# A change to a kernel

A Trainium2 kernel in raw Bass. Each change is traced through the code before it is run; then its result is given, and at the end why.

## The inputs

From the reference program:

~~~python
kernel_name = 'mk_conv_seq_d2_conv_nchw1024_r4_e644af'
~~~

The reference program's inputs, by name, type and shape:

~~~text
x: float32 [4, 256, 16, 16]
L0_conv_w1: float32 [64, 256, 1, 1]
L0_conv_gn1_scale: float32 [64]
L0_conv_gn1_bias: float32 [64]
L0_conv_w_off: float32 [27, 64, 3, 3]
L0_conv_b_off: float32 [27]
L0_conv_w2: float32 [64, 64, 3, 3]
L0_conv_gn2_scale: float32 [64]
L0_conv_gn2_bias: float32 [64]
L0_conv_w3: float32 [256, 64, 1, 1]
L0_conv_gn3_scale: float32 [256]
L0_conv_gn3_bias: float32 [256]
L1_conv_w1: float32 [64, 256, 1, 1]
L1_conv_peg_w: float32 [64, 1, 3, 3]
L1_conv_peg_b: float32 [64]
L1_conv_w2: float32 [64, 64, 3, 3]
L1_conv_w3: float32 [256, 64, 1, 1]
L1_conv_bn1_g: float32 [64]
L1_conv_bn1_b: float32 [64]
L1_conv_bn1_m: float32 [64]
L1_conv_bn1_v: float32 [64]
L1_conv_bn2_g: float32 [64]
L1_conv_bn2_b: float32 [64]
L1_conv_bn2_m: float32 [64]
L1_conv_bn2_v: float32 [64]
L1_conv_bn3_g: float32 [256]
L1_conv_bn3_b: float32 [256]
L1_conv_bn3_m: float32 [256]
L1_conv_bn3_v: float32 [256]
~~~

## The kernel

This version passes the check below. Parts that the changes do not touch are left out, as marked.

~~~python
from contextlib import ExitStack
import concourse.bass as bass
from concourse import mybir
P = 128
B, C, H, W = 4, 256, 16, 16
HALVES = 2
B2 = B // HALVES
N = H * W
CB = 64
TAPS = 9
OFF = 3 * TAPS
OFF_ROWS = 32
CH = C // P
PIX = B2 * N
NQ = N // P
T = B2 * NQ
ROWS_Q = H // NQ
PER_SLOT = 3
SLOT_OF = (1, 2, 0)
IDLE_FIRST = 3
TURNS = TAPS // PER_SLOT
TAPS_A = 5
BANK = 512
V_MAIN = BANK // CB
UNITS = T * HALVES
WHOLE = UNITS - HALVES
THIRDS = tuple((i, j) for i in range(WHOLE) for j in range(TURNS)) + tuple(
    (WHOLE + h, j) for j in range(TURNS) for h in range(HALVES))
def third_after(t, k):
    return THIRDS.index((HALVES * t + 1, k // PER_SLOT)) + 1
def products_before(i, j):
    return i + 1 if i < WHOLE else WHOLE + HALVES * j + i - WHOLE + 1
HP, WP = H + 2, W + 2
EPS = 1e-5
QMAX = float(2 ** 15 - 1)
LEAST_MAX = 1e-12
ROUND = 1.5 * 2.0 ** 23
SQRT2 = 1.4142135623730951
LEAST_POWER = 2.0 ** -14
F32 = mybir.dt.float32
BF16 = mybir.dt.bfloat16
I32 = mybir.dt.int32
U8 = mybir.dt.uint8
I8 = mybir.dt.int8
ALU = mybir.AluOpType
ACT = mybir.ActivationFunctionType
AX_X = mybir.AxisListType.X
(V_GN1S, V_GN1B, V_GN2S, V_GN2B, V_GN3S, V_GN3B, V_PEGB, V_BOFF, V_BNG, V_BNB, V_BNM, V_BNV) = (
    0, 1, 2, 3, 4, 8, 12, 13, 14, 18, 22, 26)
V_COLS = 30
Q_W1, Q_PEG, Q_W2, Q_W3 = 0, CH * CB, CH * CB + TAPS, CH * CB + TAPS + TAPS * CB
Q_COLS = Q_W3 + C
C_FOLD, C_COORD, C_ID, C_AVG8, C_DEV8 = 0, CB, CB + H, CB + H + P, CB + H + 2 * P
C_COLS = C_DEV8 + P
PIECES = ((0, 0, 0, 2), (0, 1, 0, 2), (1, 0, 0, 2), (1, 1, 0, 2))
IDLE = (7, 2, 3, 4, 8, 5, 1, 7, 7, 5, 0, 6, 0, 6, 0, 2, 0, 3)
def build(nc, x, first, pairs, consts, woff, grid, w2, w3, wq, out):
    with ExitStack() as ctx:
        def sb(name, shape, dt=F32):
            return ctx.enter_context(nc.sbuf_tensor(name, shape, dt))
        def ps(name, shape):
            return ctx.enter_context(nc.psum_tensor(name, shape, F32))
        def sem(name):
            return ctx.enter_context(nc.semaphore(name))
# ... lines 65 to 79 left out
        w3_sb = sb("w3_sb", [P, HALVES, C])
        wq_sb = sb("wq_sb", [P, Q_COLS])
        wq_mag = sb("wq_mag", [P, Q_COLS])
        wq_sign = sb("wq_sign", [P, Q_COLS])
        wqb = sb("wqb", [P, Q_COLS], BF16)
# ... lines 85 to 93 left out
        v_sb = sb("v_sb", [P, B, NQ, TAPS, CB])
        feat2 = sb("feat2", [P, B2, N])
        spent = [g_cols[0][h][:].rearrange("p k n -> p (k n)") for h in range(HALVES)]
        SIZE = CH * PIX * HALVES
        def pieces(t):
            return t.rearrange("p (c b h n) -> p c b h n", c=CH, b=B2, h=HALVES)
        y0 = pieces(spent[0][:, 0:SIZE])
        act = sb("act", [P, B2, N])
        quot, res = (pieces(g_cols[1][h][:].rearrange("p k n -> p (k n)")[:, 0:SIZE]) for h in range(HALVES))
        n1_hi, n1_lo = (pieces(spent[1][:, SIZE // 2 * i:SIZE // 2 * (i + 1)].bitcast(BF16)) for i in range(2))
        pads = [sb(f"pad{i}", [P, B2, HALVES, HP, WP], BF16) for i in range(2)]
        n4 = sb("n4", [P, B2, HALVES, N], BF16)
        raw = sb("raw", [P, B2, N])
        zeros = sb("zeros", [P, BANK], BF16)
        tiny_sb = sb("tiny_sb", [P, 1])
        zero_sb = sb("zero_sb", [P, 1])
        one_sb = sb("one_sb", [P, 1])
        eps_sb = sb("eps_sb", [P, 1])
        stats = sb("stats", [P, B2, 4, 6])
        mv = sb("mv", [P, B2, 4, 2])
        var = sb("var", [P, B2, 4])
        dev_sb = sb("dev_sb", [P, B2, 4])
        std = sb("std", [P, B2, 4])
        rstd = sb("rstd", [P, B2, 4])
        gn_scale = sb("gn_scale", [P, B2, 4])
        mean_gamma = sb("mean_gamma", [P, B2, 4])
        gn_bias = sb("gn_bias", [P, B2, 4])
# ... lines 121 to 132 left out
        bn_mul = sb("bn_mul", [P, 4])
        slot = [ps(f"slot{i}", [P, 2 * BANK]) for i in range(3)]
        acc = [ps(f"acc{b2}", [P, BANK]) for b2 in range(B2)]
        small = [slot[2][:, BANK * b2:BANK * b2 + BANK] for b2 in range(B2)]
        first_in, pairs_in, consts_in, woff_in, grid_in, w2_in, w3_in, wq_in, stored = (
            sem(n) for n in ("first_in", "pairs_in", "consts_in", "woff_in", "grid_in", "w2_in", "w3_in", "wq_in", "stored"))
# ... lines 139 to 149 left out
        std_ready = sem("std_ready")
# ... lines 151 to 153 left out
        om_done = sem("om_done")
        om_ready = sem("om_ready")
        om_rest_ready = sem("om_rest_ready")
# ... lines 157 to 165 left out
        v_ready = sem("v_ready")
# ... lines 167 to 172 left out
        norm3_ready = sem("norm3_ready")
        half_read = sem("half_read")
        sign_ready = sem("sign_ready")
        wq_ready = sem("wq_ready")
        placed = sem("placed")
# ... lines 178 to 186 left out
        sum_ready = sem("sum_ready")
        half_ready = sem("half_ready")
        res_ready = sem("res_ready")
        chain = sem("dve_chain")
        block = ctx.enter_context(nc.Block())
        def window(tile, b2, k):
            dy, dx = k // 3, k % 3
            return tile[:, b2, dy:dy + H, dx:dx + W]
        def inner(tile, b2):
            return tile[:, b2, 1:1 + H, 1:1 + W]
        def image(t):
            return t.rearrange("p (y x) -> p y x", y=H)
        def sums_of(n, b2):
            return acc[0][:, N:N + 8] if n == 3 else small[b2][:, 0:8]
        def rows(h):
            return slice(CB * h, CB * h + CB)
        def flat(t):
            return t.rearrange("p h n -> p (h n)")
        x_v = x.rearrange("(h b) (c p) n -> b c p h n", h=HALVES, c=CH)
        out_v = out.rearrange("(h b) (c p) n -> b c p h n", h=HALVES, c=CH)
        @block.sync
        def _(sp):
            sp.dma_start(first_sb[:], first).then_inc(first_in, 16)
            sp.dma_start(x_sb[:, 1, 0], x_v[0, 1]).then_inc(x_in[0][1], 16)
            sp.dma_start(pairs_sb[:], pairs).then_inc(pairs_in, 16)
# ... lines 212 to 216 left out
            sp.dma_start(w2_sb[:], w2).then_inc(w2_in, 16)
            sp.dma_start(wq_sb[:], wq).then_inc(wq_in, 16)
            sp.dma_start(w3_sb[:], w3).then_inc(w3_in, 16)
            for i, (c, b2, h, n) in enumerate(PIECES):
                sp.wait_ge(res_ready, i + 1)
# ... lines 222 to 226 left out
        def _(pool):
            nc.gpsimd.memset(feat[:], 0.0).then_inc(pads_zero, 1)
            for t in pads:
                nc.gpsimd.memset(t[:], 0.0).then_inc(pads_zero, 1)
            for b2 in range(B2):
                pool.wait_ge(feat_ready, b2 + 1)
                nc.gpsimd.tensor_copy(image(feat_flat[:, N * b2:N * b2 + N]), inner(feat, b2)).then_inc(flat_ready, 1)
            pool.wait_ge(wq_ready, 1)
            nc.gpsimd.tensor_tensor(
                pegq[:], fold.unsqueeze(1).to_broadcast([P, TAPS, CB]),
                wqb[:, Q_PEG:Q_PEG + TAPS].unsqueeze(2).to_broadcast([P, TAPS, CB]), ALU.mult).then_inc(placed, 1)
        @block.tensor
        def _(pe):
            def idle(n, bank):
                for _ in range(n):
                    nc.tensor.matmul(bank, zeros[:, 0:P], zeros[:], start=True, stop=True)
            spare = slot[1][:, BANK:2 * BANK]
            pe.wait_ge(zeros_ready, 1)
            idle(IDLE[0], spare)
            def conv1(b2):
                for c in range(CH):
                    pe.wait_ge(x_in[b2][c], 16)
                    for h in range(HALVES):
                        mm = nc.tensor.matmul(acc[b2][rows(h), 0:N], w1_sb[:, c, :], x_sb[:, c, b2, h, :],
                                              start=(c == 0), stop=(c == CH - 1))
                mm.then_inc(conv1_done, 1)
            def pair_sums(n, b2):
                pe.wait_ge(mv_ready, n)
                nc.tensor.matmul(sums_of(n, b2)[:, 0:2], avg2, mv[:, b2, 0, :], start=True, stop=True)
                nc.tensor.matmul(sums_of(n, b2)[:, 4:5], dev2, mv[:, b2, 0, 0:1], start=True, stop=True
                                 ).then_inc(sums_done, 1)
            pe.wait_ge(first_in, 16)
            conv1(0)
            idle(IDLE[1], spare)
            pe.wait_ge(pairs_in, 16)
            pair_sums(1, 0)
            conv1(1)
            idle(IDLE[2], spare)
            pair_sums(2, 1)
            def om_step(b2, s):
                for p in range(2):
                    k = s + TAPS_A * p
                    if k < TAPS:
                        mm = nc.tensor.matmul(slot[0][CB * p:CB * p + CB, BANK * b2:BANK * b2 + N],
                                              woff_sb[:, k, :], window(feat, b2, k), start=(s == 0),
                                              stop=(k in (TAPS_A - 1, TAPS - 1)))
                return mm
            def om_turn(b2):
                pe.wait_ge(om_ready, b2 + 1)
                pe.wait_ge(om_rest_ready, b2 + 1)
                for q in range(NQ):
                    at = N * b2 + P * q
                    mm = nc.tensor.matmul(slot[1][:, BANK * b2 + CB * q:BANK * b2 + CB * q + CB],
                                          om_sb[:, at:at + P], fold, start=True, stop=True)
                mm.then_inc(omt_done, 1)
            pe.wait_ge(woff_in, 16)
            for b2 in range(B2):
                pe.wait_ge(feat_ready, b2 + 1)
                for s in range(TAPS_A):
                    mm = om_step(b2, s)
                    if b2 == 1 and s == 1:
                        pe.wait_ge(consts_in, 16)
                        om_turn(0)
                mm.then_inc(om_done, 1)
            v_banks = [small[0], small[1], acc[0][:], acc[1][:]]
            pe.wait_ge(w2_in, 16)
            def make_v(i):
                b2, q, h = i // 4, i // 2 % 2, i % 2
                pe.wait_ge(flat_ready, b2 + 1)
                if i >= 4:
                    pe.wait_ge(v_ready, i - 3)
                at = N * b2 + P * q
                lhs = feat_flat[rows(h), at:at + P]
                nc.tensor.matmul(v_banks[i % 4], lhs, w2_sb[rows(h), 0:BANK], start=True, stop=True
                                 ).then_inc(v_done, 1)
            def make_last_v(i):
                b2, q, h = i // 4, i // 2 % 2, i % 2
                at = BANK * h + CB * (i // 2)
                return nc.tensor.matmul(slot[0][:, at:at + CB], feat_flat[rows(h), N * b2 + P * q:N * b2 + P * q + P],
                                        w2_sb[rows(h), BANK:TAPS * CB], start=True, stop=True)
            make_v(0)
            make_v(1)
            om_turn(1)
            make_last_v(0)
            make_last_v(1)
            for i in range(2, 2 * T):
                make_v(i)
                mm = make_last_v(i)
            mm.then_inc(v_done, 1)
            def turn(n):
                i, j = THIRDS[n]
                pe.wait_ge(g_ready, products_before(i, j))
                if n < TURNS:
                    pe.wait_ge(v_ready, (1, 6, 2 * T + 1)[n])
                else:
                    pe.wait_ge(g_copied, n - TURNS + 1)
                for k in range(PER_SLOT * j, PER_SLOT * j + PER_SLOT):
                    for q in range(NQ):
                        at = CB * (NQ * (k - PER_SLOT * j) + q)
                        for r in range(HALVES):
                            mm = nc.tensor.transpose(
                                slot[SLOT_OF[n % TURNS]][:, BANK * r + at:BANK * r + at + CB],
                                g_rows[i % 3][rows(r), k, ROWS_Q * q:ROWS_Q * q + ROWS_Q, :],
                                ident[rows(r), CB * r:CB * r + CB])
                mm.then_inc(turned, 1)
            def sample(t, first_tap, last_tap):
                b2, at = t // NQ, P * (t % NQ)
                for k in range(first_tap, last_tap + 1):
                    pe.wait_ge(g_copied, third_after(t, k))
                    for q in range(NQ):
                        for h in range(HALVES):
                            mm = nc.tensor.matmul(
                                acc[b2][rows(h), at:at + P], v_sb[:, B2 * h + b2, q, k, :],
                                g_cols[t][h][:, NQ * k + q, :],
                                start=(k == 0 and q == 0), stop=(k == TAPS - 1 and q == NQ - 1))
                return mm
            def turns(first, last):
                for n in range(first, last + 1):
                    turn(n)
            turns(0, 5)
            idle(IDLE_FIRST, acc[1][:])
            sample(0, 0, 4)
            turns(6, 8)
            sample(0, 5, 6)
            turns(9, 11)
            sample(0, 7, 8)
            sample(1, 0, 3)
            turns(12, 14)
            sample(1, 4, 6)
            turns(15, 17)
            sample(1, 7, 8).then_inc(sampled, 1)
            sample(2, 0, 3)
            turns(18, 20)
            pair_sums(3, 0)
            sample(2, 4, 6)
            turns(21, 23)
            sample(2, 7, 8)
            sample(3, 0, 1)
            def conv3(b2):
                pe.wait_ge(feat2_ready, b2 + 1)
                for c in range(CH):
                    for h in range(HALVES):
                        mm = nc.tensor.matmul(slot[c][:, BANK * b2 + N * h:BANK * b2 + N * h + N],
                                              w3_sb[:, h, P * c:P * c + P], feat2[:, b2, :],
                                              start=True, stop=True)
                    mm.then_inc(conv3_done, 1)
            def eight_means(b2):
                pe.wait_ge(mv_ready, 4 + 2 * b2)
                nc.tensor.matmul(small[b2][:, 8:12], avg8, mv[:, b2, :, 0], start=True, stop=True)
                nc.tensor.matmul(small[b2][:, 12:16], dev8, mv[:, b2, :, 0], start=True, stop=True
                                 ).then_inc(sums_done, 1)
                nc.tensor.matmul(acc[0][:, 0:4], avg8, mv[:, b2, :, 1], start=True, stop=False,
                                 skip_group_check=True)
            def eight_vars(b2):
                pe.wait_ge(sq_ready, b2 + 1)
                nc.tensor.matmul(acc[0][:, 0:4], avg8, dev_sb[:, b2, :], start=False, stop=True,
                                 skip_group_check=True
                                 ).then_inc(sq_done, 1)
            def spread_max(n, b2):
                biased = n >= 3
                if biased:
                    pe.wait_ge(raw_ready, B2 * (n - 3) + b2 + 1)
                else:
                    pe.wait_ge(max_ready, B2 * (n - 1) + b2 + 1)
                nc.tensor.matmul(small[b2][:, P:2 * P], mx[:, n, b2:b2 + 1].to_broadcast([P, P]), ident,
                                 start=not biased, stop=True, is_transpose=not biased,
                                 skip_group_check=True).then_inc(max_spread, 1)
            def spread_bias(n, b2):
                nc.tensor.matmul(small[b2][:, P:2 * P], bn_off[:, n - 3:n - 2].to_broadcast([P, P]), ident,
                                 start=True, stop=False, skip_group_check=True)
            pe.wait_ge(w3_in, 16)
            pe.wait_ge(g_copied, len(THIRDS))
            conv3(0)
            sample(3, 2, 5)
            eight_means(0)
            sample(3, 6, 7)
            eight_vars(0)
            sample(3, 8, 8).then_inc(sampled, 1)
            idle(IDLE[3], spare)
            pair_sums(5, 1)
            idle(IDLE[4], spare)
            conv3(1)
            spread_max(1, 0)
            idle(IDLE[5], acc[1][:])
            eight_means(1)
            idle(IDLE[6], acc[1][:])
            eight_vars(1)
            idle(IDLE[7], acc[1][:])
            spread_max(1, 1)
            idle(IDLE[8], spare)
            for b2 in range(B2):
                for part, ready in ((n1_lo, lo_ready), (n1_hi, hi_ready)):
                    if part is n1_hi or b2 == 1:
                        idle(IDLE[14 + (part is n1_hi) + 2 * b2 - 1], spare)
                    for c in range(CH):
                        pe.wait_ge(ready, CH * b2 + c + 1)
                        for h in range(HALVES):
                            mm = nc.tensor.matmul(acc[b2][rows(h), 0:N], wqb[:, Q_W1 + CB * c:Q_W1 + CB * c + CB],
                                                  part[:, c, b2, h, :], start=(part is n1_lo and c == 0),
                                                  stop=(part is n1_hi and c == CH - 1))
                mm.then_inc(qconv_done, 1)
                if b2 == 1:
                    spread_max(2, 0)
                    idle(IDLE[17], spare)
                    spread_max(2, 1)
            idle(IDLE[9], spare)
            def parts_ready(n, b2):
                pe.wait_ge(lo_ready, CH * B2 + HALVES * (B2 * (n - 2) + b2 + 1))
                pe.wait_ge(hi_ready, CH * B2 + HALVES * (B2 * (n - 2) + b2 + 1))
            def window_conv(weights, pad, n):
                for b2 in range(B2):
                    parts_ready(n, b2)
                    for k in range(TAPS):
                        for h in range(HALVES):
                            mm = nc.tensor.matmul(acc[b2][rows(h), 0:N], weights(k), window(pad[:, b2], h, k),
                                                  start=(k == 0), stop=(k == TAPS - 1))
                    mm.then_inc(qconv_done, 1)
                for b2 in range(B2):
                    spread_bias(n + 1, b2)
# ... lines 446 to 448 left out
                idle(IDLE[11 + 2 * (n - 2)], spare)
            pe.wait_ge(placed, 1)
            window_conv(lambda k: pegq[:, k, :], pads[0], 2)
            window_conv(lambda k: wqb[:, Q_W2 + CB * k:Q_W2 + CB * k + CB], pads[1], 3)
            for c in range(CH):
                for b2 in range(B2):
                    parts_ready(4, b2)
                    nc.tensor.matmul(slot[c][:, BANK * b2:BANK * b2 + BANK], wqb[:, Q_W3 + P * c:Q_W3 + P * c + P],
                                     flat(n4[:, b2]), start=True, stop=True).then_inc(qconv_done, 1)
        @block.scalar
        def _(a):
            a.dma_start(x_sb[:, 0, 0], x_v[0, 0]).then_inc(x_in[0][0], 16)
            nc.scalar.preload_act_table(ACT.Sqrt)
            a.wait_ge(bn_var_ready, 1)
            nc.scalar.activation(bn_std[:], bn_std[:], ACT.Sqrt).then_inc(bn_std_ready, 1)
            def root(done, b2):
                a.wait_ge(var_ready, done)
                nc.scalar.activation(std[:, b2, 0:1], var[:, b2, 0:1], ACT.Sqrt, bias=eps_sb[:, 0:1]
                                     ).then_inc(std_ready, 1)
            def normalise(done, b2, dst, src, ready):
                a.wait_ge(gn_ready, 2 * done)
                nc.scalar.activation(dst, src, ACT.Relu, bias=gn_bias[:, b2, 0:1], scale=gn_scale[:, b2, 0:1]
                                     ).then_inc(ready, 1)
# ... lines 472 to 476 left out
            def copy_om_rest(b2):
                a.wait_ge(om_done, b2 + 1)
                nc.scalar.activation(om_sb[CB:P, N * b2:N * b2 + N], slot[0][CB:P, BANK * b2:BANK * b2 + N],
                                     ACT.Copy).then_inc(om_rest_ready, 1)
            def make_mask(b2):
                a.wait_ge(omt_ready, b2 + 1)
                nc.scalar.activation(mask[:, b2], omt_sb[:, b2, :, :, 2 * TAPS:OFF], ACT.Sigmoid
                                     ).then_inc(mask_ready, 1)
            def copy_omt(b2):
                a.wait_ge(omt_done, b2 + 1)
                nc.scalar.activation(omt_sb[:, b2].rearrange("p q h o -> p (q h o)"),
                                     slot[1][:, BANK * b2:BANK * b2 + NQ * CB], ACT.Copy).then_inc(omt_ready, 1)
                make_mask(b2)
            def distance(t):
                a.wait_ge(diff_ready, t - 1)
                v = hats[:, t].rearrange("p h a k y -> p (h a k y)")
                nc.scalar.activation(v, v, ACT.Abs).then_inc(abs_ready, 1)
                a.wait_ge(abs_ready, t - 1)
                nc.scalar.activation(v, v, ACT.Relu, bias=one_sb[:, 0:1], scale=-1.0).then_inc(relu1_ready, 1)
            v_banks = [small[0], small[1], acc[0][:], acc[1][:]]
            def copy_v(i):
                b2, q, h = i // 4, i // 2 % 2, i % 2
                a.wait_ge(v_done, i + 1)
                nc.scalar.activation(v_sb[:, B2 * h + b2, q, 0:V_MAIN, :].rearrange("p k o -> p (k o)"),
                                     v_banks[i % 4], ACT.Copy).then_inc(v_ready, 1)
            copy_om_rest(0)
            nc.scalar.preload_act_table(ACT.Sigmoid)
            make_mask(0)
            copy_om_rest(1)
            copy_v(0)
            copy_v(1)
            copy_omt(1)
            nc.scalar.preload_act_table(ACT.Sqrt)
            for i in range(2, 2 * T):
                copy_v(i)
            a.wait_ge(v_done, 2 * T + 1)
            for h in range(HALVES):
                last = nc.scalar.activation(v_sb[:, B2 * h:B2 * h + B2, :, V_MAIN, :],
                                            slot[0][:, BANK * h:BANK * h + T * CB].rearrange(
                                                "p (b q o) -> p b q o", b=B2, q=NQ), ACT.Copy)
            last.then_inc(v_ready, 1)
            def copy_g(n):
                i, j = THIRDS[n]
                per = PER_SLOT * NQ
                a.wait_ge(turned, n + 1)
                src = slot[SLOT_OF[n % TURNS]][:].rearrange("p (r n) -> p r n", r=HALVES)[:, :, 0:per * CB]
                dst = g_cols[i // HALVES][i % HALVES][:, per * j:per * j + per, :]
                nc.scalar.activation(dst.rearrange("p k (r n) -> p k r n", r=HALVES),
                                     src.rearrange("p r (k n) -> p k r n", k=per), ACT.Copy).then_inc(g_copied, 1)
            for n in range(len(THIRDS)):
                copy_g(n)
                if n == 5:
                    distance(2)
                if n == 10:
                    a.wait_ge(wq_in, 16)
                    nc.scalar.activation(wq_sign[:], wq_sb[:], ACT.Sign).then_inc(sign_ready, 1)
                if n == 8:
                    distance(3)
                if n == 13:
                    nc.scalar.activation(wq_mag[:], wq_sb[:], ACT.Abs).then_inc(sign_ready, 1)
                if n == 16:
                    a.wait_ge(sign_ready, 2)
                    nc.scalar.activation(wq_mag[:], wq_mag[:], ACT.Identity, scale=SQRT2, bias=tiny_sb[:, 0:1]
                                         ).then_inc(sign_ready, 1)
                if n == 18:
                    root(3, 0)
                if n == 19:
                    normalise(3, 0, feat2[:, 0, :], acc[0][:, 0:N], feat2_ready)
            def norm3(b2):
                a.wait_ge(gn_ready, 2 * (4 + 2 * b2))
                for i in (0, 1, 2):
                    c, h = i // HALVES, i % HALVES
                    if c == 1:
                        a.wait_ge(half_read, b2 + 1)
                    nc.scalar.activation(y0[:, c, b2, h, :], slot[c][:, BANK * b2 + N * h:BANK * b2 + N * h + N],
                                         ACT.Identity, bias=gn_bias[:, b2, i:i + 1], scale=gn_scale[:, b2, i:i + 1]
                                         ).then_inc(norm3_ready, 1)
            def relu0(b2):
                a.wait_ge(sum_ready, 4 * b2 + 4)
                nc.scalar.activation(flat(y0[:, 0, b2]), flat(y0[:, 0, b2]), ACT.Relu).then_inc(relu_ready, 1)
            def root4(b2):
                a.wait_ge(sums_done, 4 + 2 * b2)
                nc.scalar.activation(dev_sb[:, b2, :], small[b2][:, 12:16], ACT.Square).then_inc(sq_ready, 1)
                a.wait_ge(sq_done, b2 + 1)
                nc.scalar.activation(std[:, b2, :], acc[0][:, 0:4], ACT.Sqrt, bias=eps_sb[:, 0:1]
                                     ).then_inc(std_ready, 1)
            root4(0)
            norm3(0)
            root(4, 1)
            normalise(5, 1, feat2[:, 1, :], acc[1][:, 0:N], feat2_ready)
            relu0(0)
            root4(1)
            norm3(1)
            relu0(1)
            def high_part(dst, src, done):
                a.wait_ge(quot_ready, done)
                nc.scalar.activation(dst, src, ACT.Copy, scale=256.0).then_inc(hi_ready, 1)
            def byte(t, n, dt):
                return t.bitcast(dt).rearrange("p (n e) -> p n e", e=4)[:, :, n]
            for b2 in range(B2):
                for c in range(CH):
                    high_part(flat(n1_hi[:, c, b2]), byte(flat(quot[:, c, b2]), 1, I8), CH * b2 + c + 1)
            q2 = quot[:, 0, 0].rearrange("p b n -> p (b n)")
            def high_parts(n, dst):
                for b2 in range(B2):
                    for h in range(HALVES):
                        src = byte(q2[rows(h), N * b2:N * b2 + N], 1, I8)
                        high_part(dst(b2, h), image(src) if n < 4 else src, CH * B2 + B2 * (n - 2) + b2 + 1)
            a.wait_ge(pads_zero, 3)
            for n in (2, 3):
                high_parts(n, lambda b2, h: inner(pads[n - 2][CB:P, b2], h))
                for b2 in range(B2):
                    a.wait_ge(raw_ready, B2 * (n - 2) + b2 + 1)
                    nc.scalar.activation(act[:, b2, :], raw[:, b2, :], ACT.Relu, bias=bn_off[:, n - 2:n - 1]
                                         ).then_inc(act_ready, 1)
            high_parts(4, lambda b2, h: n4[CB:P, b2, h, :])
            for i, (c, b2, h, n) in enumerate(PIECES):
# ... lines 594 to 596 left out
                piece = flat(res[:, c, b2, h:h + n])
                nc.scalar.activation(piece, piece, ACT.Relu, bias=bn_off[:, 2 + c:3 + c]).then_inc(res_ready, 1)
        @block.vector
        def _(dve):
            count = [0]
            def settle(ins):
                count[0] += 1
                ins.then_inc(chain, 1)
                dve.wait_ge(chain, count[0])
            def before_next(ins):
                count[0] += 1
                ins.then_inc(chain, 1)
            tt, ts, stt = nc.vector.tensor_tensor, nc.vector.tensor_scalar, nc.vector.scalar_tensor_tensor
            nc.vector.memset(zeros[:], 0.0).then_inc(zeros_ready, 1)
            nc.vector.memset(eps_sb[:], EPS)
            nc.vector.memset(zero_sb[:], 0.0)
            nc.vector.memset(one_sb[:], 1.0)
            nc.vector.memset(tiny_sb[:], 1e-20 * SQRT2)
            dve.wait_ge(first_in, 16)
            ts(bn_std[:], vec[:, V_BNV:V_BNV + 4], EPS, None, ALU.add).then_inc(bn_var_ready, 1)
            def moments(b2):
                settle(nc.vector.bn_stats(stats[:, b2, 0, :], acc[b2][:, 0:N]))
                nc.vector.bn_aggr(mv[:, b2, 0, :], stats[:, b2, 0, :]).then_inc(mv_ready, 1)
            def pair_var(done, b2):
                dve.wait_ge(sums_done, done)
                sums = sums_of(done, b2)
                ts(var[:, b2, 0:1], sums[:, 4:5], sums[:, 4:5], sums[:, 1:2], ALU.mult, ALU.add
                   ).then_inc(var_ready, 1)
            def pair_scale(done, b2, gamma, beta):
                before_next(tt(mean_gamma[:, b2, 0:1], sums_of(done, b2)[:, 0:1], vec[:, gamma:gamma + 1], ALU.mult))
                dve.wait_ge(std_ready, done)
                settle(nc.vector.reciprocal(rstd[:, b2, 0:1], std[:, b2, 0:1]))
                tt(gn_scale[:, b2, 0:1], rstd[:, b2, 0:1], vec[:, gamma:gamma + 1], ALU.mult).then_inc(gn_ready, 1)
                stt(gn_bias[:, b2, 0:1], mean_gamma[:, b2, 0:1], rstd[:, b2, 0:1], vec[:, beta:beta + 1], ALU.mult,
                    ALU.subtract, reverse1=True).then_inc(gn_ready, 1)
            dve.wait_ge(conv1_done, 1)
            moments(0)
# ... lines 634 to 639 left out
            def add_grid(b2):
                dve.wait_ge(om_done, b2 + 1)
                stt(om_sb[0:CB, N * b2:N * b2 + N], slot[0][0:CB, BANK * b2:BANK * b2 + N],
                    vec[0:CB, V_BOFF:V_BOFF + 1], grid_sb[:, N * b2:N * b2 + N], ALU.add, ALU.add
                    ).then_inc(om_ready, 1)
            def differences(t):
                dve.wait_ge(omt_ready, t // NQ + 1)
                return tt(hats[:, t].rearrange("p h a k y -> p h (a k) y"),
                          omt_sb[:, t // NQ, t % NQ, :, 0:2 * TAPS].unsqueeze(3).to_broadcast(
                              [P, HALVES, 2 * TAPS, H]),
                          coord.unsqueeze(1).unsqueeze(1).to_broadcast([P, HALVES, 2 * TAPS, H]), ALU.subtract)
            def make_hats(t):
                v = hats[:, t].rearrange("p h a k y -> p (h a k y)")
                settle(ts(v.bitcast(I32), v.bitcast(I32), 0x7FFFFFFF, None, ALU.bitwise_and))
                ts(v, v, 1.0, 1.0, ALU.min, ALU.subtract).then_inc(hats_made, 1)
            def apply_mask(t):
                if t < NQ:
                    dve.wait_ge(hats_made, t + 1)
                else:
                    dve.wait_ge(relu1_ready, t - 1)
                dve.wait_ge(mask_ready, t // NQ + 1)
                tt(hats[:, t, :, 1], hats[:, t, :, 1],
                   mask[:, t // NQ, t % NQ].unsqueeze(3).to_broadcast([P, HALVES, TAPS, H]), ALU.mult
                   ).then_inc(hats_ready, 1)
            def make_g(i, first_tap=0, last_tap=TAPS - 1):
                t, h = i // HALVES, i % HALVES
                taps = slice(first_tap, last_tap + 1)
                shape = [P, last_tap + 1 - first_tap, H, W]
                dve.wait_ge(hats_ready, t + 1)
                if i >= 3:
                    dve.wait_ge(turned, TURNS * (i - 2))
                tt(g_rows[i % 3][:, taps], hats[:, t, h, 1, taps].unsqueeze(3).to_broadcast(shape),
                   hats[:, t, h, 0, taps].unsqueeze(2).to_broadcast(shape), ALU.mult).then_inc(g_ready, 1)
            dve.wait_ge(grid_in, 16)
            dve.wait_ge(consts_in, 16)
# ... lines 675 to 678 left out
            settle(tt(bn_off[:], bn_inv[:], vec[:, V_BNM:V_BNM + 4], ALU.mult))
            settle(tt(bn_off[:], vec[:, V_BNB:V_BNB + 4], bn_off[:], ALU.subtract))
            settle(stt(bn_off[:, 0:1], bn_inv[:, 0:1], vec[:, V_PEGB:V_PEGB + 1], bn_off[:, 0:1], ALU.mult, ALU.add))
            settle(ts(bn_minus[:], bn_off[:, 0:2], -1.0, None, ALU.mult))
            dve.wait_ge(omt_done, 1)
            nc.vector.tensor_copy(omt_sb[:, 0].rearrange("p q h o -> p (q h o)"), slot[1][:, 0:NQ * CB]
                                  ).then_inc(omt_ready, 1)
            settle(differences(0))
            make_hats(0)
            add_grid(1)
            apply_mask(0)
            make_g(0)
            make_g(1)
            settle(differences(1))
            make_hats(1)
            apply_mask(1)
            make_g(2)
            differences(2).then_inc(diff_ready, 1)
            make_g(3)
            differences(3).then_inc(diff_ready, 1)
            apply_mask(2)
            make_g(4)
            make_g(5)
            apply_mask(3)
            def make_third(j, h):
                make_g(WHOLE + h, PER_SLOT * j, PER_SLOT * j + PER_SLOT - 1)
            make_third(0, 0)
            make_third(0, 1)
            make_third(1, 0)
            dve.wait_ge(sampled, 1)
            moments(0)
            make_third(1, 1)
            make_third(2, 0)
            pair_var(3, 0)
            pair_scale(3, 0, V_GN2S, V_GN2B)
            make_third(2, 1)
            def eight_moments(b2):
                for c in range(CH):
                    dve.wait_ge(conv3_done, CH * b2 + c + 1)
                    for h in range(HALVES):
                        last = nc.vector.bn_stats(stats[:, b2, HALVES * c + h, :],
                                                  slot[c][:, BANK * b2 + N * h:BANK * b2 + N * h + N])
                    settle(last)
                    for i in range(HALVES * c, HALVES * c + HALVES):
                        last = nc.vector.bn_aggr(mv[:, b2, i, :], stats[:, b2, i, :])
                last.then_inc(mv_ready, 1)
            def eight_scale(b2):
                dve.wait_ge(sq_ready, b2 + 1)
                before_next(tt(mean_gamma[:, b2, :], small[b2][:, 8:12], vec[:, V_GN3S:V_GN3S + CH * HALVES],
                               ALU.mult))
                dve.wait_ge(std_ready, 4 + 2 * b2)
                settle(nc.vector.reciprocal(rstd[:, b2, :], std[:, b2, :]))
                tt(gn_scale[:, b2, :], rstd[:, b2, :], vec[:, V_GN3S:V_GN3S + CH * HALVES], ALU.mult
                   ).then_inc(gn_ready, 1)
                settle(tt(dev_sb[:, b2, :], rstd[:, b2, :], mean_gamma[:, b2, :], ALU.mult))
                tt(gn_bias[:, b2, :], vec[:, V_GN3B:V_GN3B + CH * HALVES], dev_sb[:, b2, :], ALU.subtract
                   ).then_inc(gn_ready, 1)
            def norm3(b2):
                dve.wait_ge(gn_ready, 2 * (4 + 2 * b2))
                ts(y0[:, 1, b2, 1, :], slot[1][:, BANK * b2 + N:BANK * b2 + 2 * N], gn_scale[:, b2, 3:4],
                   gn_bias[:, b2, 3:4], ALU.mult, ALU.add).then_inc(half_read, 1)
            def residual(b2):
                for i, normed in ((3, 0), (0, 1), (1, 2), (2, 3)):
                    c, h = i // HALVES, i % HALVES
                    if normed:
                        dve.wait_ge(norm3_ready, 3 * b2 + normed)
                    else:
                        dve.wait_ge(half_read, b2 + 1)
                    last = nc.vector.tensor_tensor_reduce(y0[:, c, b2, h, :], y0[:, c, b2, h, :], x_sb[:, c, b2, h, :],
                                                          1.0, 0.0, ALU.add, ALU.max, piece_max[:, b2, i:i + 1])
                    last.then_inc(sum_ready, 1)
                dve.wait_ge(sum_ready, 4 * b2 + 4)
                nc.vector.tensor_reduce(mx[:, 1, b2:b2 + 1], piece_max[:, b2, :], AX_X, ALU.max
                                        ).then_inc(max_ready, 1)
                return ts(flat(y0[:, 1, b2]), flat(y0[:, 1, b2]), 0.0, None, ALU.max)
            def first_half_max(n, floor):
                dve.wait_ge(max_spread, B2 * (n - 1) + 1)
                settle(nc.vector.tensor_reduce(first_max[:, n:n + 1], small[0][:, P:2 * P], AX_X, ALU.max))
                settle(ts(first_scale[:, n:n + 1], first_max[:, n:n + 1], floor, 1.0 / QMAX, ALU.max, ALU.mult))
            def make_scale(n):
                dve.wait_ge(max_spread, B2 * (n - 1) + 2)
                settle(nc.vector.tensor_tensor_reduce(unused[:], small[1][:, P:2 * P],
                                                      zero_sb[:].to_broadcast([P, P]), 1.0 / QMAX,
                                                      first_scale[:, n:n + 1], ALU.add, ALU.max,
                                                      q_scale[:, n:n + 1]))
                settle(nc.vector.reciprocal(q_inv[:, n:n + 1], q_scale[:, n:n + 1]))
            dve.wait_ge(sign_ready, 3)
            settle(ts(wq_mag[:].bitcast(I32), wq_mag[:].bitcast(I32), 0x7F800000, None, ALU.bitwise_and))
            settle(ts(wq_mag[:], wq_mag[:], LEAST_POWER, 1.0, ALU.max, ALU.min))
            tt(wqb[:], wq_mag[:], wq_sign[:], ALU.mult).then_inc(wq_ready, 1)
            eight_moments(0)
            eight_scale(0)
            norm3(0)
            dve.wait_ge(sampled, 2)
            moments(1)
            pair_var(5, 1)
            pair_scale(5, 1, V_GN2S, V_GN2B)
            residual(0)
            eight_moments(1)
# ... lines 778 to 780 left out
            last = residual(1)
            settle(last)
            make_scale(1)
            def quotient(n, dst, src):
                ts(dst, src, q_inv[:, n:n + 1], ROUND, ALU.mult, ALU.add).then_inc(quot_ready, 1)
            def byte(t, n, dt):
                return t.bitcast(dt).rearrange("p (n e) -> p n e", e=4)[:, :, n]
            def low_part(dst, src, done):
                dve.wait_ge(quot_ready, done)
                nc.vector.tensor_copy(dst, src).then_inc(lo_ready, 1)
            def low1(i):
                b2, c = i // CH, i % CH
                low_part(flat(n1_lo[:, c, b2]), byte(flat(quot[:, c, b2]), 0, U8), i + 1)
# ... lines 794 to 806 left out
                def quotients(b2):
                    if n > 2:
                        dve.wait_ge(act_ready, B2 * (n - 3) + b2 + 1)
                    quotient(n, q2[:, N * b2:N * b2 + N], srcs[b2])
                def low_parts(b2):
                    for h in range(HALVES):
                        low = byte(q2[rows(h), N * b2:N * b2 + N], 0, U8)
                        low_part(dst(b2, h), image(low) if n < 4 else low, CH * B2 + B2 * (n - 2) + b2 + 1)
# ... lines 815 to 823 left out
            for b2 in range(B2):
                dve.wait_ge(qconv_done, b2 + 1)
                nc.vector.tensor_reduce(mx[:, 2, b2:b2 + 1], acc[b2][:, 0:N], AX_X, ALU.max,
                                        apply_absolute_value=True).then_inc(max_ready, 1)
                if b2 == 0:
                    settle(ts(q_floor[:], q_inv[:, 1:2], LEAST_MAX, None, ALU.mult))
# ... lines 830 to 851 left out
            for i, (c, b2, h, n) in enumerate(PIECES):
                dve.wait_ge(qconv_done, 3 * B2 + B2 * c + b2 + 1)
                at = BANK * b2 + N * h
                stt(flat(res[:, c, b2, h:h + n]), slot[c][:, at:at + N * n], bn_mul[:, 2 + c:3 + c],
                    flat(y0[:, c, b2, h:h + n]), ALU.mult, ALU.add).then_inc(sum_ready, 1)
            dve.wait_ge(sum_ready, 4 * B2 + len(PIECES))
            ts(res[:, c, b2, 1, :], res[:, c, b2, 1, :], bn_off[:, 2 + c:3 + c], 0.0, ALU.add, ALU.max
               ).then_inc(half_ready, 1)
def kernel(**inputs):
# ... lines 861 to 868 left out
    def both(col, v):
        vec[:CB, col] = v
        vec[CB:, col] = v
# ... lines 872 to 917 left out
    args = [nc.dram_tensor(k, v.shape, F32, kind="ExternalInput").ap() for k, v in arrays.items()]
    out = nc.dram_tensor("out", (B, C, N), F32, kind="ExternalOutput").ap()
# ... lines 920 to 923 left out
~~~

## The check

Each version is built for the chip and then run in the instruction-level simulator with its race detector on. The run must end, and the outputs must be finite and agree with the reference within bounds. A version can fail by a data race, a semaphore race, a deadlock, NaN or inf, wrong values, a read of memory that it has not written, or a refusal by the build. The simulator fills memory that was never written with NaN and refuses most reads of bytes that still belong to an earlier tile.

## Change 1, to the kernel above

~~~diff
--- before.py
+++ after.py
@@ -17,7 +17,6 @@
 ROWS_Q = H // NQ
 PER_SLOT = 3
 SLOT_OF = (1, 2, 0)
-IDLE_FIRST = 3
 TURNS = TAPS // PER_SLOT
 TAPS_A = 5
 BANK = 512
@@ -105,7 +104,6 @@
         n4 = sb("n4", [P, B2, HALVES, N], BF16)
         raw = sb("raw", [P, B2, N])
         zeros = sb("zeros", [P, BANK], BF16)
-        tiny_sb = sb("tiny_sb", [P, 1])
         zero_sb = sb("zero_sb", [P, 1])
         one_sb = sb("one_sb", [P, 1])
         eps_sb = sb("eps_sb", [P, 1])
@@ -196,6 +194,8 @@
             return tile[:, b2, 1:1 + H, 1:1 + W]
         def image(t):
             return t.rearrange("p (y x) -> p y x", y=H)
+        def conv3_out(c, h):
+            return slot[h][:, BANK * c:BANK * c + N]
         def sums_of(n, b2):
             return acc[0][:, N:N + 8] if n == 3 else small[b2][:, 0:8]
         def rows(h):
@@ -304,14 +304,11 @@
                 at = BANK * h + CB * (i // 2)
                 return nc.tensor.matmul(slot[0][:, at:at + CB], feat_flat[rows(h), N * b2 + P * q:N * b2 + P * q + P],
                                         w2_sb[rows(h), BANK:TAPS * CB], start=True, stop=True)
-            make_v(0)
-            make_v(1)
-            om_turn(1)
-            make_last_v(0)
-            make_last_v(1)
-            for i in range(2, 2 * T):
+            for i in range(2 * T):
                 make_v(i)
                 mm = make_last_v(i)
+                if i == 5:
+                    om_turn(1)
             mm.then_inc(v_done, 1)
             def turn(n):
                 i, j = THIRDS[n]
@@ -344,7 +341,6 @@
                 for n in range(first, last + 1):
                     turn(n)
             turns(0, 5)
-            idle(IDLE_FIRST, acc[1][:])
             sample(0, 0, 4)
             turns(6, 8)
             sample(0, 5, 6)
@@ -364,11 +360,13 @@
             sample(3, 0, 1)
             def conv3(b2):
                 pe.wait_ge(feat2_ready, b2 + 1)
+                if b2 == 1:
+                    pe.wait_ge(norm3_ready, 3)
+                    pe.wait_ge(half_read, 1)
                 for c in range(CH):
                     for h in range(HALVES):
-                        mm = nc.tensor.matmul(slot[c][:, BANK * b2 + N * h:BANK * b2 + N * h + N],
-                                              w3_sb[:, h, P * c:P * c + P], feat2[:, b2, :],
-                                              start=True, stop=True)
+                        mm = nc.tensor.matmul(conv3_out(c, h), w3_sb[rows(h), h, P * c:P * c + P],
+                                              feat2[rows(h), b2, :], start=True, stop=True)
                     mm.then_inc(conv3_done, 1)
             def eight_means(b2):
                 pe.wait_ge(mv_ready, 4 + 2 * b2)
@@ -402,9 +400,10 @@
             sample(3, 6, 7)
             eight_vars(0)
             sample(3, 8, 8).then_inc(sampled, 1)
-            idle(IDLE[3], spare)
+            pe.wait_ge(std_ready, 4)
+            idle(IDLE[3], acc[0][:])
             pair_sums(5, 1)
-            idle(IDLE[4], spare)
+            idle(IDLE[4], acc[0][:])
             conv3(1)
             spread_max(1, 0)
             idle(IDLE[5], acc[1][:])
@@ -503,12 +502,10 @@
             nc.scalar.preload_act_table(ACT.Sigmoid)
             make_mask(0)
             copy_om_rest(1)
-            copy_v(0)
-            copy_v(1)
-            copy_omt(1)
-            nc.scalar.preload_act_table(ACT.Sqrt)
-            for i in range(2, 2 * T):
+            for i in range(2 * T):
                 copy_v(i)
+                if i == 5:
+                    copy_omt(1)
             a.wait_ge(v_done, 2 * T + 1)
             for h in range(HALVES):
                 last = nc.scalar.activation(v_sb[:, B2 * h:B2 * h + B2, :, V_MAIN, :],
@@ -532,23 +529,17 @@
                     nc.scalar.activation(wq_sign[:], wq_sb[:], ACT.Sign).then_inc(sign_ready, 1)
                 if n == 8:
                     distance(3)
-                if n == 13:
-                    nc.scalar.activation(wq_mag[:], wq_sb[:], ACT.Abs).then_inc(sign_ready, 1)
-                if n == 16:
-                    a.wait_ge(sign_ready, 2)
-                    nc.scalar.activation(wq_mag[:], wq_mag[:], ACT.Identity, scale=SQRT2, bias=tiny_sb[:, 0:1]
-                                         ).then_inc(sign_ready, 1)
-                if n == 18:
+                if n == 19:
+                    nc.scalar.preload_act_table(ACT.Sqrt)
+                if n == 21:
                     root(3, 0)
-                if n == 19:
+                if n == 22:
                     normalise(3, 0, feat2[:, 0, :], acc[0][:, 0:N], feat2_ready)
             def norm3(b2):
                 a.wait_ge(gn_ready, 2 * (4 + 2 * b2))
                 for i in (0, 1, 2):
                     c, h = i // HALVES, i % HALVES
-                    if c == 1:
-                        a.wait_ge(half_read, b2 + 1)
-                    nc.scalar.activation(y0[:, c, b2, h, :], slot[c][:, BANK * b2 + N * h:BANK * b2 + N * h + N],
+                    nc.scalar.activation(y0[:, c, b2, h, :], conv3_out(c, h),
                                          ACT.Identity, bias=gn_bias[:, b2, i:i + 1], scale=gn_scale[:, b2, i:i + 1]
                                          ).then_inc(norm3_ready, 1)
             def relu0(b2):
@@ -611,7 +602,6 @@
             nc.vector.memset(eps_sb[:], EPS)
             nc.vector.memset(zero_sb[:], 0.0)
             nc.vector.memset(one_sb[:], 1.0)
-            nc.vector.memset(tiny_sb[:], 1e-20 * SQRT2)
             dve.wait_ge(first_in, 16)
             ts(bn_std[:], vec[:, V_BNV:V_BNV + 4], EPS, None, ALU.add).then_inc(bn_var_ready, 1)
             def moments(b2):
@@ -702,22 +692,22 @@
             apply_mask(3)
             def make_third(j, h):
                 make_g(WHOLE + h, PER_SLOT * j, PER_SLOT * j + PER_SLOT - 1)
-            make_third(0, 0)
-            make_third(0, 1)
-            make_third(1, 0)
+            for j in range(TURNS):
+                for h in range(HALVES):
+                    make_third(j, h)
             dve.wait_ge(sampled, 1)
             moments(0)
-            make_third(1, 1)
-            make_third(2, 0)
+            dve.wait_ge(wq_in, 16)
+            settle(ts(wq_mag[:].bitcast(I32), wq_sb[:].bitcast(I32), 0x7FFFFFFF, None, ALU.bitwise_and))
             pair_var(3, 0)
             pair_scale(3, 0, V_GN2S, V_GN2B)
-            make_third(2, 1)
+            settle(ts(wq_mag[:], wq_mag[:], SQRT2, 1e-20 * SQRT2, ALU.mult, ALU.add))
             def eight_moments(b2):
                 for c in range(CH):
                     dve.wait_ge(conv3_done, CH * b2 + c + 1)
                     for h in range(HALVES):
                         last = nc.vector.bn_stats(stats[:, b2, HALVES * c + h, :],
-                                                  slot[c][:, BANK * b2 + N * h:BANK * b2 + N * h + N])
+                                                  conv3_out(c, h))
                     settle(last)
                     for i in range(HALVES * c, HALVES * c + HALVES):
                         last = nc.vector.bn_aggr(mv[:, b2, i, :], stats[:, b2, i, :])
@@ -735,7 +725,7 @@
                    ).then_inc(gn_ready, 1)
             def norm3(b2):
                 dve.wait_ge(gn_ready, 2 * (4 + 2 * b2))
-                ts(y0[:, 1, b2, 1, :], slot[1][:, BANK * b2 + N:BANK * b2 + 2 * N], gn_scale[:, b2, 3:4],
+                ts(y0[:, 1, b2, 1, :], conv3_out(1, 1), gn_scale[:, b2, 3:4],
                    gn_bias[:, b2, 3:4], ALU.mult, ALU.add).then_inc(half_read, 1)
             def residual(b2):
                 for i, normed in ((3, 0), (0, 1), (1, 2), (2, 3)):
@@ -762,7 +752,7 @@
                                                       first_scale[:, n:n + 1], ALU.add, ALU.max,
                                                       q_scale[:, n:n + 1]))
                 settle(nc.vector.reciprocal(q_inv[:, n:n + 1], q_scale[:, n:n + 1]))
-            dve.wait_ge(sign_ready, 3)
+            dve.wait_ge(sign_ready, 1)
             settle(ts(wq_mag[:].bitcast(I32), wq_mag[:].bitcast(I32), 0x7F800000, None, ALU.bitwise_and))
             settle(ts(wq_mag[:], wq_mag[:], LEAST_POWER, 1.0, ALU.max, ALU.min))
             tt(wqb[:], wq_mag[:], wq_sign[:], ALU.mult).then_inc(wq_ready, 1)
~~~

### Trace

1. Hunks in order.
- `IDLE_FIRST` and its `idle` into `acc[1]` go; `tiny_sb` and its memset go.
- New `conv3_out(c, h)` = `slot[h]` bank c, columns 0..255, with no b2 in the index.
- PE V loop: `make_v(i)`, `make_last_v(i)` for i = 0..7, with `om_turn(1)` after i = 5 instead of after `make_v(1)`. Touches `slot[0]`, `slot[1]` bank 1, `small`, `acc`.
- `conv3`: waits on `norm3_ready` 3 and `half_read` 1 for b2 = 1; 64-row operands.
- PE: wait `std_ready` 4, with two idles moved from `spare` to `acc[0]`.
- ACT: `copy_omt(1)` after `copy_v(5)`; `wq_mag` work removed; Sqrt preload at n = 19, `root(3, 0)` at 21, `normalise` at 22; `half_read` wait in `norm3` removed.
- DVE: the six thirds in one run; `wq_mag` built on DVE; `sign_ready` wait 3 becomes 1; readers use `conv3_out`.

2. `idle(IDLE_FIRST, acc[1][:])` carried no wait, so nothing is lost with it. `tiny_sb` had one printed reader, the removed `ACT.Identity`, and that goes too. Both close.

3. V loop. Question: which waits stood between the offset convolution's results in `slot[0]` and `make_last_v`, and do they still?
`om_step(b2, s)` writes `slot[0][CB * p:CB * p + CB, BANK * b2:BANK * b2 + N]`. So b2 = 0 fills bank 0, columns 0..255, and b2 = 1 fills bank 1, flat columns 512..767, each on all 128 partitions. `mm.then_inc(om_done, 1)` follows each.
Readers of bank 1 are ACT `copy_om_rest(1)`, `slot[0][CB:P, 512:768]` after `om_done` 2, incrementing `om_rest_ready` to 2; and DVE `add_grid(1)`, `slot[0][0:CB, 512:768]`, incrementing `om_ready` to 2.
`make_last_v(i)` writes `slot[0][:, at:at + CB]` with `at = BANK * h + CB * (i // 2)`. i = 0 gives bank 0 columns 0..63; i = 1 gives flat 512..575; i = 2 gives 64..127; i = 3 gives 576..639; i = 7 gives 704..767.

4. Old order: `make_v(0)`, `make_v(1)`, `om_turn(1)`, then `make_last_v(0)`. `om_turn(1)` opens with `pe.wait_ge(om_ready, 2)` and `pe.wait_ge(om_rest_ready, 2)`, which are exactly the completions of both bank 1 readers. All `make_last_v` calls stood behind them.
New order on PE after the `om_done` 2 matmul: wait `w2_in` 16; `make_v(0)` waits `flat_ready` 1; `make_last_v(0)`; `make_v(1)` waits `flat_ready` 1; `make_last_v(1)`.
Bank 0 is covered: `om_turn(0)` ran at b2 = 1, s = 1 with waits for `om_ready` 1 and `om_rest_ready` 1.
For bank 1, can `flat_ready` 1 imply the reads? It is incremented by the GpSimd `tensor_copy` of `feat`, after `feat_ready` 1; it has no link to `om_done` 2. `w2_in` is a DMA completion, equally unrelated. `if i >= 4: pe.wait_ge(v_ready, i - 3)` first acts at i = 4: `v_ready` 1 comes from `copy_v(0)`, which ACT issues after `copy_om_rest(1)`, but nothing there covers DVE, and i = 1 and i = 3 have already written bank 1 by then.
So `make_last_v(1)` writes `slot[0][0:128, 512:576]` with no order against ACT's read of partitions 64..127 or DVE's read of partitions 0..63 of the same columns.

5. Does timing hide it? ACT may start its bank 1 read once `om_done` reaches 2, while PE has only two matmuls and `make_last_v(0)` before its write. DVE reaches `add_grid(1)` only after `wait_ge(omt_done, 1)`, the omt copy, `settle(differences(0))` and `make_hats(0)`, so its read may come well after the overwrite. The Trainium skill asks that PSUM be guarded by semaphore per bank and quadrant, and says a matmul write beside another engine's read there is a collision that the hardware does not arbitrate. No printed line closes this. The access pair is unordered; values in `om_sb` columns 256..319 would also be at risk.

6. Does the moved `om_turn(1)` deadlock? It waits for `om_ready` 2 from `add_grid(1)`, which needs `om_done` 2 and earlier DVE work fed by `om_turn(0)`. ACT's `copy_omt(1)` sits after `copy_v(5)`, and PE issues `make_v(5)` before `om_turn(1)`. `make_v(6)` waits `v_ready` 3. No cycle.

7. `conv3_out`. Row tile h writes `slot[h]`, so two row tiles never share a bank. c = 0 fills bank 0 of slots 0 and 1, c = 1 fills bank 1. DVE `bn_stats` for c = 0 reads bank 0 while PE writes bank 1. For b2 = 1 reuse, the readers are three ACT passes (`norm3_ready` 3) and one DVE pass (`half_read` 1), and `bn_stats` precedes `gn_ready`. The new PE waits cover all of them.

8. Removed `half_read` wait in ACT `norm3`: ACT reads `slot[0]` bank 0, `slot[1]` bank 0 and `slot[0]` bank 1, while DVE reads `slot[1]` bank 1. The banks are disjoint, so the wait is not needed.

9. `pe.wait_ge(std_ready, 4)`: roots 1, 2, 3 and `root4(0)` make 4, and `root4(0)` needs `sq_done` 1 from the earlier `eight_vars(0)`. It is the read of `acc[0][:, 0:4]` that this protects from the idles. `idle(IDLE[8], spare)` overwrites `conv3_out(1, 1)` only after `spread_max(1, 1)` waits `max_ready` 2, which follows `residual(1)` and its `half_read` 2.

10. DVE thirds: `make_third(2, 1)` has i = 7 and waits `turned` 15, issued by PE before `sampled` 1. `moments(0)` then feeds `pair_sums(3, 0)`, ahead of turns 21..23, and `root(3, 0)` after `copy_g(21)` has its input. No cycle. `wq_mag` is now written and read on DVE with `settle` between, after `wq_in` 16; `sign_ready` reaches 1 from `ACT.Sign`. Fine.

11. Lines 778 to 780 and part of `window_conv` are left out.

12. Ranking: one fault found, the missing guard on `slot[0]` bank 1 before `make_last_v(1)` and `make_last_v(3)`. The missing order is there on every schedule, and the race detector should meet it early, before any output exists to be compared. The forecast is a data race.

Verdict before the run: it fails with a data race (chance of passing: 3 in 100).

### Result

The version failed with a data race.

~~~text
PsumBankConflict: PSUM bank conflict (core 0): Activation READ(slot0) and the earlier PE WRITE(slot0) both use PSUM bank 1, partitions 64-95, and nothing orders them: the earlier instruction is PE instruction #52 and engine Activation is only synchronized with PE instructions through #44.
Prior Instruction I-157 :  PE Matmult out=[dt.float32@slot0_set+576:[[1024, 128], [1, 64]]] in=[dt.float32@w2_sb_set+37376:[[576, 64], [1, 64]], dt.float32@feat_flat_set+32896:[[512, 64], [1, 128]]] start_tensor_calc=True stop_tensor_calc=True tile_size=(64, 128) tile_position=(64, 0) 
Current Instruction I-939 : ACT Activation wait:S[om_done]>=2 out=[dt.float32@om_sb_set+33024:[[512, 64], [1, 256]]] in=[dt.float32@slot0_set+66048:[[1024, 64], [1, 256]], 0, 1, 0] func=ActivationFunctionType.Copy  update:S[om_rest_ready]++1
~~~

## Trying a fix

Step 4 found this: PE #52 is `make_last_v(3)` (column 576); `copy_om_rest(1)` reads from 66048 = 64 * 1024 + 512. Both `om_turn(1)` waits must precede `make_last_v(1)`. Likewise `turn(0)` overwrites `slot[1]` bank 1 after `v_ready` 1, which no longer covers `copy_omt(1)`; 7 does.

~~~diff
--- before.py
+++ after.py
@@ -307,4 +307,7 @@
             for i in range(2 * T):
                 make_v(i)
+                if i == 1:
+                    pe.wait_ge(om_ready, 2)
+                    pe.wait_ge(om_rest_ready, 2)
                 mm = make_last_v(i)
                 if i == 5:
@@ -315,5 +318,5 @@
                 pe.wait_ge(g_ready, products_before(i, j))
                 if n < TURNS:
-                    pe.wait_ge(v_ready, (1, 6, 2 * T + 1)[n])
+                    pe.wait_ge(v_ready, (7, 6, 2 * T + 1)[n])
                 else:
                     pe.wait_ge(g_copied, n - TURNS + 1)
~~~

The two waits put both bank 1 readers before `make_last_v(1)`. `v_ready` 7 comes from `copy_v(6)`, which ACT issues after `copy_omt(1)`, so `turn(0)` follows that read. No cycle appears: `add_grid(1)` and `copy_om_rest(1)` need only earlier PE work, and `make_v(6)` precedes `turn(0)`. `om_turn(1)` keeps its place. The remaining risk is a later fault in the reworked `conv3` banks or in left-out lines. Chance of passing: 87 in 100.

The patched version passed the check.

The run confirms both hunks together; neither was tested alone, no run showed the `slot[1]` hazard, and the patched version was not run on a chip. The patch cures the race by placing the two waits right after `make_v(1)`, so of the `make_last_v` calls only `make_last_v(0)` now stands ahead of them; `om_turn(1)`'s matmuls stay where the change put them. "no longer covers" is false: `v_ready` 1 never did; `make_v(7)`'s wait for 4 did. "need only earlier PE work" omits `grid_in` and DVE's first `omt_ready`. `v_ready` 7 also waits for `copy_v(6)`; `omt_ready` 2 would suffice.

## Why change 1 failed

The rule is the Trainium skill's PSUM page's: guard by bank and quadrant. Before the change, the waits inside `om_turn(1)` stood ahead of all `make_last_v` calls. A chip would be harmed: the write can replace sums not yet read, or collide with the read.

The same rule governs `slot[1]` bank 1. There `copy_omt(1)` preceded `copy_v(2)`, so `make_v(7)`'s wait for `v_ready` 4 put it before `turn(0)`.

The trace in hindsight. The forecast was right. Steps 3 and 4 decided it. The message names one of the two writes that step 12 listed, against ACT's read; the DVE read is not named. Step 12 leaves out `make_last_v(5)`, which also stands before `om_turn(1)` and has no order against DVE's read.

Step 12's "one fault found" is short by one. Step 6 tested the moved `om_turn(1)` and `copy_omt(1)` only for a cycle and never set `copy_omt(1)`'s read of `slot[1]` columns 512 to 639 against `turn(0)`'s write; in the failing version no wait orders them. The patched version orders them, though no run reported that pair.

Step 9's "roots 1, 2" rests on left-out lines. The failing run leaves steps 7 to 10 unsettled; the patched version keeps the lines they judge, and it passed.

To carry over. When a call holding semaphore waits is moved later on an engine's queue, list every write that formerly stood behind those waits and check whether another engine's access to the same PSUM bank and quadrant is still ordered against it. When a reader is moved later as well, check that some wait before the next write to its bank and quadrant still covers it.
